# A change to a kernel

A Trainium2 kernel in raw Bass. Each change is traced through the code before it is run; then its result is given, and at the end why.

## The inputs

From the reference program:

~~~python
kernel_name = 'mk_cond_resid_d2_seqx_r4_fb6a28'
~~~

The reference program's inputs, by name, type and shape:

~~~text
x: float32 [4, 512, 256]
cond_1024: float32 [4, 256]
L0_cond_w_q: float32 [256, 256]
L0_cond_b_q: float32 [256]
L0_cond_w_k: float32 [256, 256]
L0_cond_b_k: float32 [256]
L0_cond_w_v: float32 [256, 256]
L0_cond_b_v: float32 [256]
L0_cond_w_o: float32 [256, 256]
L0_cond_b_o: float32 [256]
L0_cond_w_f1: float32 [256, 1024]
L0_cond_b_f1: float32 [1024]
L0_cond_w_f2: float32 [1024, 256]
L0_cond_b_f2: float32 [256]
L0_cond_w_ada: float32 [256, 1536]
L0_cond_b_ada: float32 [1536]
L1_cond_Wx: float32 [256, 1024]
L1_cond_Wh: float32 [256, 1024]
L1_cond_b: float32 [1024]
~~~

## The kernel

This version passes the check below. Parts that the changes do not touch are left out, as marked.

~~~python
import math
from contextlib import ExitStack
import numpy as np
import concourse.bass as bass
from concourse import mybir
F32 = mybir.dt.float32
F16 = mybir.dt.float16
I32 = mybir.dt.int32
ALU = mybir.AluOpType
ACT = mybir.ActivationFunctionType
AX = mybir.AxisListType
B, T, D, H, FF, P = 4, 512, 256, 16, 1024, 128
HD = D // H
KD = D // P
KF = FF // P
NB = T // P
NT = B * NB
HP = H // 2
GC = 4 * D // P
EPS, LN_EPS = 1e-7, 1e-6
MAX_TANH = float(np.float32(1.0 - 1e-5))
REACH = float(np.arctanh(np.float64(MAX_TANH)))
# ... lines 23 to 25 left out
TINY = 1e-30
# ... lines 27 to 29 left out
SERIES_BELOW = 0.01
class Chain:
    def __init__(self, eng, sem, held, per_round):
        self.eng, self.sem, self.held, self.per_round, self.base, self.n = eng, sem, held, per_round, 0, 0
    def round(self, number):
        self.base, self.n = (number - 1) * self.per_round, 0
    def link(self, ins):
        self.n += 1
# ... lines 38 to 76 stand in the diff
    ctx = ExitStack()
    with ctx:
        def sb(name, shape, dt=F32):
            return ctx.enter_context(nc.sbuf_tensor(name, shape, dt))
        def sem(name):
            return ctx.enter_context(nc.semaphore(name))
        wo = sb("wo", [P, KD, D])
        wf1 = sb("wf1", [P, KD, FF])
        wf2 = sb("wf2", [P, KF, D])
        wx = sb("wx", [P, KD, 4 * D])
        wh16 = sb("wh16", [P, 2, KD, 4 * D], F16)
        bo = sb("bo", [P, D])
        bf1c = sb("bf1c", [P, KF])
        bf2 = sb("bf2", [P, D])
        blc = sb("blc", [P, GC])
        blc2 = sb("blc2", [P, GC])
        badac = sb("badac", [P, 6 * KD])
        ident = sb("ident", [P, P])
        ident16 = sb("ident16", [P, P], F16)
        ones = sb("ones", [P, P])
        adac = sb("adac", [P, 6 * KD, B])
        rows = sb("rows", [P, 4, D])
        cst = sb("cst", [P, 3, NT])
        big1 = sb("big1", [P, 8])
        sc = sb("sc", [P, NUMBERS])
        unit = sb("unit", [P, GC])
        h0c = sb("h0c", [P, GC, B])
# ... lines 104 to 108 left out
        mv1 = sb("mv1", [P, 2])
# ... lines 110 to 113 left out
        oT = sb("oT", [P, 2, KD, NB, B, RING])
# ... lines 115 to 120 left out
        uo = sb("uo", [P, 2, D])
        osq = sb("osq", [P, D])
        oS = sb("oS", [P, D])
# ... lines 124 to 130 stand in the diff
        wqkv = place[:, 0:1536].rearrange("p (k a d) -> p k a d", k=KD, a=3)
# ... lines 132 to 138 stand in the diff
        xn = sb("xn", [P, D])
        uT = sb("uT", [P, 2, KD, P])
        usq = sb("usq", [P, KD, P])
        wh = oT[:, :, :, :, :, :].rearrange("p a k w b t -> p (a k w b t)").rearrange("p (k n) -> p k n", k=KD)
        v32 = osq[:].rearrange("p (h e) -> p h e", h=H)
# ... lines 144 to 162 left out
        pV, pM, pP = bank[2], bank[3], bank[4]
        def half_words(i):
            return bank[i].bitcast(F16)
        names = """achain ada_s adap c0t c0t_s consts dinit gp gp_s h0_s h0p held hsc
            l_A l_F l_O l_c l_cc l_gA l_gF l_gO l_hi l_hs l_ig l_init l_lo l_oU l_tA l_tC l_tF l_tO l_x0
            ld_b ld_c ld_h ld_w ld_x0 ld_x1 ld_x2 ld_x3 ld_r0 ld_r1 ld_r2 ln1 ln1z lnr o_d0 o_d1 o_s o_T
# ... lines 169 to 175 stand in the diff
            eng.wait_ge(s[name], value)
            eng.sem_inc(s["held"], 1)
        at = {}
        def num(name, w=1):
            if name not in at:
                at[name] = (sum(v[1] for v in at.values()), w)
                assert sum(v[1] for v in at.values()) <= NUMBERS
# ... lines 183 to 188 stand in the diff
            g = nc.gpsimd
            a, b, c = num(f"a{w}", w), num(f"b{w}", w), num(f"c{w}", w)
            nc_, nd = num(f"nc{w}", w), num(f"nd{w}", w)
            ch.link(g.tensor_tensor(a, m, m, ALU.mult))
            ch.link(g.tensor_tensor(b, a, var, ALU.add))
            ch.link(g.tensor_scalar(nsq, b, float(D), None, ALU.mult))
            power(ch, a, nsq, HALF_UP, w)
            ch.link(g.tensor_scalar(nd, a, EPS, None, ALU.max))
            ch.link(g.tensor_scalar(nc_, nd, MAX_TANH, None, ALU.min))
            ch.link(g.tensor_scalar(a, nc_, 1.0, None, ALU.add))
            ch.link(g.tensor_scalar(b, nc_, -1.0, 1.0, ALU.mult, ALU.add))
            power(ch, c, b, DOWN, w)
            g.tensor_tensor(num(f"z{w}", w), a, c, ALU.mult).then_inc(done, 1)
        def to_norm(ch, w, m, var, k_out, km_out, done, km_out_scaled=True):
            g = nc.gpsimd
            a, b, c = num(f"a{w}", w), num(f"b{w}", w), num(f"c{w}", w)
            nc_, nd, lam, L = num(f"nc{w}", w), num(f"nd{w}", w), num(f"lam{w}", w), num(f"L{w}", w)
            n2, ser = num(f"n2{w}", w), num(f"ser{w}", w)
            power(ch, a, nd, DOWN, w)
            ch.link(g.tensor_tensor(b, L, a, ALU.mult))
            ch.link(g.tensor_scalar(lam, b, 0.5, None, ALU.mult))
            ch.link(g.tensor_tensor(n2, nc_, nc_, ALU.mult))
            ch.link(g.tensor_scalar(ser, n2, 1.0 / 9, 1.0 / 7, ALU.mult, ALU.add))
            for term in (1.0 / 5, 1.0 / 3, 1.0):
                ch.link(g.tensor_tensor(a, ser, n2, ALU.mult))
                ch.link(g.tensor_scalar(ser, a, term, None, ALU.add))
            ch.link(g.tensor_scalar(c, n2, SERIES_BELOW, None, ALU.is_lt))
            ch.link(g.tensor_tensor(a, ser, lam, ALU.subtract))
            ch.link(g.tensor_tensor(b, a, c, ALU.mult))
            ch.link(g.tensor_tensor(a, lam, b, ALU.add))
            ch.link(g.tensor_tensor(b, a, a, ALU.mult))
            ch.link(g.tensor_tensor(c, b, var, ALU.mult))
            ch.link(g.tensor_scalar(b, c, LN_EPS, None, ALU.add))
            power(ch, c, b, HALF_DOWN, w)
            ch.link(g.tensor_tensor(b, a, c, ALU.mult))
            ch.link(g.tensor_tensor(a, b, m, ALU.mult))
            ch.link(g.tensor_copy(k_out, b))
            g.tensor_scalar(km_out, a if km_out_scaled else m, -1.0, None, ALU.mult).then_inc(done, 1)
        def clip(ch, dst, nsq, w, a, b, done=None):
            g = nc.gpsimd
            ch.link(g.tensor_scalar(a, nsq, TINY, None, ALU.max))
            power(ch, b, a, HALF_DOWN, w)
            last = g.tensor_scalar(dst, b, REACH, 1.0, ALU.mult, ALU.min)
            if done is None:
# ... lines 233 to 238 stand in the diff
        def gate_cols(which, r):
            bk, g0, n = GATE_BANKS[which]
            return bk[:, r * n * B * 2:(r + 1) * n * B * 2].rearrange("p (c e) -> p c e", e=2)
        WLOADS = 9
        W1 = 2 * HD + 1
        def x_of(n):
# ... lines 245 to 251 stand in the diff
            sp.dma_start(c0, cond).then_inc(s["ld_c"], 16)
            for j in range(NB):
# ... lines 254 to 256 left out
            sp.dma_start(wo[:], w_o.rearrange("(k p) n -> p k n", p=P)).then_inc(s["ld_w"], 16)
            sp.dma_start(wf1[:], w_f1.rearrange("(k p) n -> p k n", p=P)).then_inc(s["ld_w"], 16)
            sp.dma_start(wf2[:], w_f2.rearrange("(k p) n -> p k n", p=P)).then_inc(s["ld_w"], 16)
            sp.dma_start(wx[:], w_x.rearrange("(k p) n -> p k n", p=P)).then_inc(s["ld_w"], 16)
            sp.dma_start(bf1c[:], b_f1.rearrange("(c p) -> p c", p=P), allow_slow_non_contiguous=True).then_inc(s["ld_w"], 16)
            sp.dma_start(blc[:], b_l.rearrange("(c p) -> p c", p=P), allow_slow_non_contiguous=True).then_inc(s["ld_w"], 16)
            def load_rows(n):
                for b in range(B):
                    sp.dma_start(xr[RING * b:RING * (b + 1), n % 3, :], x[b, RING * n:RING * (n + 1), :]).then_inc(s[f"ld_r{n % 3}"], 16)
# ... lines 266 to 277 left out
        def _(pool):
# ... lines 279 to 317 left out
            def merged(k, r):
                F = lambda name: num(name, 2 * H)[:, k % 2 * H:(k % 2 + 1) * H]
                if r == 2:
# ... lines 321 to 324 left out
                    g.tensor_scalar(num("smn", H), num("ssn", H), REACH * REACH, None, ALU.min).then_inc(s["m_mn"], 1)
# ... lines 326 to 328 left out
                    ch.link(g.tensor_tensor(num("fd", H), num("fr", H), F("rd"), ALU.mult))
                if r == 4:
                    hold(pool, "m_now", k + 1)
                    ch.link(g.tensor_scalar(one("nown"), one("now"), 1.0 / (HEAD * HEAD), None, ALU.mult))
                    clip(ch, one("sow"), one("nown"), 1, one("cam"), one("cbm"))
                    ch.link(g.tensor_scalar(num("fe", H), num("fd", H), one("sow"), None, ALU.mult))
# ... lines 335 to 399 stand in the diff
        def _(pe):
            mm, tr = nc.tensor.matmul, nc.tensor.transpose
# ... lines 402 to 413 left out
            tr(bank[6][0:1, 0:P], big1[:, 2:3], ident[:]).then_inc(s["wmax"], 1)
            pe.wait_ge(s["pk"], 2)
            mm(bank[6][:, 256:257], ones[0:1, :], big1[0:1, 4:5], start=True, stop=True).then_inc(s["wmax"], 1)
# ... lines 417 to 468 left out
            def scores(m):
                k, h = m // H, m % H
                j, b, hp, half = k // B, k % B, h // 2, h % 2
# ... lines 472 to 488 left out
            def attention(t):
                if t - 5 in HEAD_AT:
                    weighted(HEAD_AT[t - 5])
                if t in HEAD_AT:
                    scores(HEAD_AT[t])
            def wait_pM(use, n):
# ... lines 495 to 576 stand in the diff
                    cols = gate_cols(which, r)[:, c * B:(c + 1) * B, :]
                    for kc in range(KD):
                        for half in range(2):
                            last = mm(cols, wh16[:, half, kc, (g0 + c) * P:(g0 + c + 1) * P], hl[:, :, kc, :, 2].rearrange("p e b -> p b e"),
                                      start=False, stop=c == w - 1 and kc == KD - 1 and half == 1, skip_group_check=True)
                return last
            def step(i):
# ... lines 584 to 586 left out
                gate_products(0, i % ROUND).then_inc(s["l_A"], 1)
                gate_products(1, i % ROUND).then_inc(s["l_F"], 1)
                gate_products(2, i % ROUND).then_inc(s["l_O"], 1)
            def out_rows(n):
                pe.wait_ge(s["l_hs"], RING * (n + 1))
                wait_pM("out", n)
# ... lines 593 to 613 stand in the diff
                    mm(pF[:, D:2 * D], ident16[:], zeros[:], start=False, stop=False, skip_group_check=True)
            for t in range(FIRST, T):
                if t >= 0:
                    step(t)
                pieces(t, attention, merged, post, out_rows)
# ... lines 619 to 622 left out
        def _(act):
            A = nc.scalar.activation
# ... lines 625 to 627 left out
            for i, bias in enumerate((b_q, b_k, b_v)):
                act.dma_start(bqkv[:, i, :], bias.partition_broadcast(P)).then_inc(s["ld_b"], 16)
            act.dma_start(bo[:], b_o.partition_broadcast(P)).then_inc(s["ld_b"], 16)
            act.dma_start(bf2[:], b_f2.partition_broadcast(P)).then_inc(s["ld_b"], 16)
            for i, part in enumerate((2, 5, 4, 3)):
                act.dma_start(rows[:, i, :], b_ada[part * D:(part + 1) * D].partition_broadcast(P)).then_inc(s["ld_b"], 16)
# ... lines 634 to 636 left out
            def norm_x(k, b, first):
                if not first:
                    act.wait_ge(s["p_xT"], k)
                A(xn[:], xin[:, bass.ds(k, 1), :].rearrange("p o d -> p (o d)") if not first else xin[:, 0, :], ACT.Identity,
                  scale=kap[:, bass.ds(k, 1)] if not first else kap[:, 0:1],
                  bias=kmn[:, bass.ds(k, 1)] if not first else kmn[:, 0:1]).then_inc(s["p_xn"], 1)
                act.wait_ge(s["p_xT"], k + 1)
                for c in range(KD):
                    last = A(uT[:, 0, c, :], bank[0][:, c * P:(c + 1) * P], ACT.Identity,
                             scale=adac[:, KD + c, bass.ds(b, 1)] if not first else adac[:, KD + c, 0:1],
                             bias=adac[:, c, bass.ds(b, 1)] if not first else adac[:, c, 0:1])
# ... lines 648 to 672 left out
            def attention(t):
                if t - 1 in HEAD_AT:
# ... lines 675 to 677 left out
                    A(weights[:, m % 4, 0, :], bank[m % 2], ACT.Exp, scale=1.0 / (math.sqrt(HD) * QK_UP * QK_UP)).then_inc(s["t_e"], 1)
                if t in HEAD_AT:
# ... lines 680 to 683 left out
                    A(w32[:, m % 4, :], bank[m % 2], ACT.Exp, scale=1.0 / (math.sqrt(HD) * QK_UP * QK_UP)).then_inc(s["t_E"], 1)
            def merged(k, r):
                if r == 1:
                    act.wait_ge(s["t_u"], 2 * k + 2)
# ... lines 688 to 769 stand in the diff
                A(tA[:], gA[:], ACT.Tanh, scale=down).then_inc(s["l_tA"], 1)
                act.wait_ge(s["l_gF"], m)
                A(cmul[:, :, 1], gF[:], ACT.Tanh, scale=down).then_inc(s["l_tF"], 1)
                act.wait_ge(s["l_gO"], m)
                A(tO[:], gO[:], ACT.Tanh, scale=down).then_inc(s["l_tO"], 1)
                act.wait_ge(s["l_c"], m)
                A(tC, cnew[:, :, 2], ACT.Tanh, scale=0.5).then_inc(s["l_tC"], 1)
# ... lines 777 to 781 left out
        def _(v):
# ... lines 783 to 806 left out
            def link(ins):
                nonlocal nv
                nv += 1
                ins.then_inc(s["vchain"], 1)
                v.wait_ge(s["vchain"], nv)
# ... lines 812 to 910 left out
            def attention(t):
# ... lines 912 to 915 left out
                if m % 8 == 7:
                    k, at_ = m // H, m % H // 8 * 8
# ... lines 918 to 922 left out
                    d.reciprocal(num("rd", 2 * H)[:, k % 2 * H + at_:k % 2 * H + at_ + 8], two[:, :, HD]).then_inc(s["t_rd"], 1)
                    halves = bass.AP(two.tensor, two.offset, [two.ap[0], [W1, 8], [1, HD], [HD + 1, 2]])
                    d.tensor_reduce(uo[:, k % 2, at_ * HD:(at_ + 8) * HD].rearrange("p (h e) -> p h e", e=HD), halves,
                                    axis=AX.X, op=ALU.add).then_inc(s["t_u"], 1)
            def merged(k, r):
                by_head = lambda t: t.rearrange("p (h e) -> p h e", e=HD)
                if r == 2:
# ... lines 930 to 932 left out
                    d.tensor_reduce(num("ssh", H), by_head(osq[:]), axis=AX.X, op=ALU.add).then_inc(s["m_ss"], 1)
                if r == 4:
                    v.wait_ge(s["m_mn"], k + 1)
                    d.tensor_reduce(one("now"), num("smn", H), axis=AX.X, op=ALU.add).then_inc(s["m_now"], 1)
                if r == 7:
                    v.wait_ge(s["m_F"], k + 1)
                    if k >= 1:
                        v.wait_ge(s["m_oT"], k)
# ... lines 941 to 966 stand in the diff
                    v.wait_ge(s["n_km"], n + 1)
# ... lines 968 to 994 stand in the diff
                v.wait_ge(s["l_A"], m)
                d.tensor_reduce(gA[:], gate_cols(0, i % ROUND), axis=AX.X, op=ALU.add).then_inc(s["l_gA"], 1)
                v.wait_ge(s["l_F"], m)
                d.tensor_reduce(gF[:], gate_cols(1, i % ROUND), axis=AX.X, op=ALU.add).then_inc(s["l_gF"], 1)
                v.wait_ge(s["l_O"], m)
                d.tensor_reduce(gO[:], gate_cols(2, i % ROUND), axis=AX.X, op=ALU.add).then_inc(s["l_gO"], 1)
                v.wait_ge(s["l_tA"], m)
                d.scalar_tensor_tensor(cadd[:, :, 2], tA[:, 0:8], 1.0, tA[:, 8:16], ALU.add, ALU.mult).then_inc(s["l_ig"], 1)
                v.wait_ge(s["l_ig"], m)
                v.wait_ge(s["l_tF"], m)
                d.tensor_tensor_scan(cnew[:].rearrange("p c e -> p (c e)"), cmul[:].rearrange("p c e -> p (c e)"),
                                     cadd[:].rearrange("p c e -> p (c e)"), 0.0, ALU.mult, ALU.add).then_inc(s["l_c"], 1)
                v.wait_ge(s["l_tO"], m)
                d.tensor_scalar(oU, tO[:], 1.0, 0.5 * H_UP, ALU.add, ALU.mult).then_inc(s["l_oU"], 1)
# ... lines 1009 to 1013 left out
                d.tensor_tensor_scan(lo3, ot3[:].rearrange("p c e -> p (c e)"), hi3, 0.0, ALU.mult, ALU.subtract).then_inc(s["l_lo"], 1)
                d.tensor_copy(cadd[:, :, 0:2], cnew[:, :, 2:3].to_broadcast([P, KD * B, 2])).then_inc(s["l_cc"], 1)
                n = i // RING
                d.tensor_tensor(hs[:, n % 2, :, :, i % RING], by_k(oU), by_k(tC), ALU.mult).then_inc(s["l_hs"], 1)
            def out_rows(n):
# ... lines 1019 to 1021 left out
                d.scalar_tensor_tensor(ot[n % 2], pM[:, 0:D], 1.0 / H_UP, X_of(n), ALU.mult, ALU.add).then_inc(s["o_s"], 1)
            v.wait_ge(s["p_kT"], NT + 1)
# ... lines 1024 to 1032 stand in the diff
            out_rows(NT - 1)
_INS = ["x", "cond_1024"] + [f"L0_cond_{n}" for n in ("w_q", "b_q", "w_k", "b_k", "w_v", "b_v", "w_o", "b_o", "w_f1", "b_f1",
                                                        "w_f2", "b_f2", "w_ada", "b_ada")] + ["L1_cond_Wx", "L1_cond_Wh", "L1_cond_b"]
# ... lines 1036 to 1050 left out
~~~

## The check

Each version is built for the chip and then run in the instruction-level simulator with its race detector on. The run must end, and the outputs must be finite and agree with the reference within bounds. A version can fail by a data race, a semaphore race, a deadlock, NaN or inf, wrong values, a read of memory that it has not written, or a refusal by the build. The simulator fills memory that was never written with NaN and refuses most reads of bytes that still belong to an earlier tile.

## Change 1, to the kernel above

~~~diff
--- before.py
+++ after.py
@@ -38,39 +38,48 @@
         ins.then_inc(self.sem, 1)
         self.eng.wait_ge(self.sem, self.base + self.n)
         self.eng.sem_inc(self.held, 1)
+    def send(self, ins):
+        self.n += 1
+        ins.then_inc(self.sem, 1)
     def full(self):
         assert self.n == self.per_round, (self.n, self.per_round)
 NUMBERS = 800
-FIRST = -126
-PAUSE = 48
+FIRST = -147
+PAUSE = 65
+ROW_TILE = 64
+SETTLE = 12
 HEADS = B * NB * H
 RING = 32
 ROUND = 16
 LN2 = math.log(2.0)
-LIGHT, HEAVY, EARLY = 3000, 3600, 1300
+WF1_AT = (26, 27, 28, 29, 30, 31, 33, 34)
+WF2_AT = (35, 36, 37, 42, 42, 43, 43, 44)
+GATES_AT = (57, 58, 59, 60, 61, 62, 63, 63)
+WANTED, EARLY = 2900, 1300
 def head_slot(n):
     block = n // (B * H)
     i = n % (B * H)
-    return (FIRST + i, i, 64 + 2 * i, 192 + 2 * i)[block]
+    return (FIRST + i, FIRST + B * H + 4 + i, 19 + 2 * i, 147 + 2 * i)[block]
 def merged_slot(k):
     return head_slot(H * k + H - 1) + 6
 HEAD_AT = {head_slot(n): n for n in range(HEADS)}
-PM_READ = {"merged": "m_oc", "rows": "n_n1", "norm": "n_nfc", "out": "o_s"}
+PM_READ = {"merged": ("m_oc", 1), "rows": ("n_v", 1), "norm": ("n_nfc", 1), "gates": ("n_xc", GC), "out": ("o_s", 1)}
 PM_ORDER = [use for slot, rank, use in sorted(
-    [(merged_slot(k) + 8, 0, ("merged", k)) for k in range(NT)] +
-    [(RING * n - PAUSE, 2, ("rows", n)) for n in range(NT)] +
-    [(RING * n - PAUSE + 30, 1, ("norm", n)) for n in range(NT)] +
-    [(RING * n + RING + 1, 3, ("out", n)) for n in range(NT)])]
+    [(merged_slot(k) + SETTLE, 0, ("merged", k)) for k in range(NT)] +
+    [(RING * n - PAUSE + 1, 2, ("rows", n)) for n in range(NT)] +
+    [(RING * n - PAUSE + 38, 1, ("norm", n)) for n in range(NT)] +
+    [(RING * n - PAUSE + 57, 1, ("gates", n)) for n in range(NT)] +
+    [(RING * n + RING + 4, 3, ("out", n)) for n in range(NT)])]
 def pieces(g, attention, merged, post, out):
     attention(g)
     for k in range(NT):
-        if 0 <= g - merged_slot(k) <= 8:
+        if 0 <= g - merged_slot(k) <= SETTLE:
             merged(k, g - merged_slot(k))
     newest = (g + PAUSE) // RING
     for n in (newest - 1, newest):
-        if 0 <= n < NT and g + PAUSE - RING * n < PAUSE:
+        if 0 <= n < NT and g + PAUSE - RING * n < ROW_TILE:
             post(n, g + PAUSE - RING * n)
-    if g > RING and g % RING == 1:
+    if g > RING and g % RING == 4:
         out(g // RING - 1)
 def bass_hyperbolic_block_then_lstm(nc, x, cond, w_q, b_q, w_k, b_k, w_v, b_v, w_o, b_o, w_f1, b_f1, w_f2, b_f2,
                                     w_ada, b_ada, w_x, w_h, b_l, out):
@@ -124,7 +133,7 @@
         wada = qTs[:, 0:6].rearrange("p n h t -> p (n h t)").bitcast(F32).rearrange("p (k n) -> p k n", k=KD)
         arena = sb("arena", [P, (NT + 1) * D])
         xin = arena[:].rearrange("p (t d) -> p t d", d=D)
-        xw = arena[:, 0:2 * RING * GC * B].rearrange("p (t g b) -> p t g b", g=GC, b=B)
+        xw = arena[:, 0:2 * RING * GC * B].rearrange("p (g b t) -> p g b t", g=GC, b=B)
         fT = arena[:, 2048:3072].rearrange("p (c t) -> p c t", c=KF)
         fsq = arena[:, 3072:4096].rearrange("p (c t) -> p c t", c=KF)
         place = sb("place", [P, 3584])
@@ -132,7 +141,7 @@
         bqkv = place[:, 1536:2304].rearrange("p (a d) -> p a d", a=3)
         lin = place[:, 2304:3072].rearrange("p (a d) -> p a d", a=3)
         qk = place[:, 3072:3584].rearrange("p (a d) -> p a d", a=2)
-        gaA, gaB, a2, un, spare, trA, trB, trC, trD, XTf, ot0, ot1 = (place[:, i * D:(i + 1) * D] for i in range(12))
+        gaA, gaB, a2, un, spare, trA, trB, trC, trD, XTf, ot0, ot1, vA = (place[:, i * D:(i + 1) * D] for i in range(13))
         ot = (ot0, ot1)
         XT = XTf.rearrange("p (k t) -> p k t", k=KD)
         tmp = sb("tmp", [P, FF])
@@ -169,7 +178,7 @@
             p_ct p_f p_fq p_h p_h2 p_hk p_hq p_kT p_kc p_lin p_ln p_mm p_n p_ns p_q p_qT p_qc p_qk p_r p_s1 p_s2 p_sq p_ss p_su
             p_uT p_usq p_v p_vh p_vl p_xT p_xn pchain pk st1 vchain wmax
             t_S t_E t_e t_l t_AV t_rd t_u m_sq m_ss m_mn m_now m_F m_oS m_oT m_oc
-            n_wo n_n1 n_xq n_ga n_n2 n_xa n_ar n_th n_ab n_w n_x2 n_s6 n_st n_z n_zi n_y n_E n_km n_u0 n_un n_nu n_su n_us n_uT n_uc
+            n_wo n_v n_n1 n_xq n_ga n_n2 n_xa n_ar n_th n_ab n_w n_x2 n_s6 n_st n_z n_zi n_y n_E n_km n_u0 n_un n_nu n_su n_us n_uT n_uc
             n_f n_fc n_fsq n_f2 n_nf n_nfc n_sf n_a2 n_ga2 n_n3 n_xa2 n_ar2 n_th2 n_ab2 n_x3 n_X n_XT n_Xc n_g n_xc""".split()
         s = {n: sem("s_" + n) for n in names}
         def hold(eng, name, value):
@@ -183,6 +192,7 @@
             o, w = at[name]
             return sc[:, o:o + w]
         HALF_DOWN, HALF_UP, DOWN = 0, 1, 2
+        one = lambda name: num(name, 1)
         def power(ch, dst, src, which, w):
             ch.link(nc.gpsimd.tensor_tensor(dst, src, cst[:, which, 0:w], ALU.pow))
         def to_ratio(ch, w, m, var, nsq, done):
@@ -233,6 +243,41 @@
                 ch.link(last)
             else:
                 last.then_inc(done, 1)
+        def row_ratio(ch, n):
+            g = nc.gpsimd
+            m, var, nsq = mv1[:, 0:1], mv1[:, 1:2], one(f"x2q{n % 2}")
+            ch.link(g.tensor_scalar(one("tb"), m, m, var, ALU.mult, ALU.add))
+            ch.link(g.tensor_scalar(nsq, one("tb"), float(D), None, ALU.mult))
+            power(ch, one("ta"), nsq, HALF_UP, 1)
+            ch.send(g.tensor_scalar(one("nd1"), one("ta"), EPS, None, ALU.max))
+            ch.link(g.tensor_scalar(one("nc1"), one("ta"), EPS, MAX_TANH, ALU.max, ALU.min))
+            ch.link(g.tensor_scalar(one("tb"), one("nc1"), -1.0, 1.0, ALU.mult, ALU.add))
+            power(ch, one("tc"), one("tb"), DOWN, 1)
+            g.tensor_scalar(one("z1"), one("nc1"), 1.0, one("tc"), ALU.add, ALU.mult).then_inc(s["n_z"], 1)
+        def row_series(ch):
+            g = nc.gpsimd
+            ch.send(g.tensor_scalar(one("z2"), one("z1"), 2.0, None, ALU.mult))
+            ch.send(g.tensor_tensor(one("ndi"), one("nd1"), cst[:, DOWN, 0:1], ALU.pow))
+            ch.send(g.tensor_scalar(one("negm"), mv1[:, 0:1], -1.0, None, ALU.mult))
+            ch.send(g.tensor_copy(one("varn"), mv1[:, 1:2]))
+            ch.link(g.tensor_tensor(one("nn"), one("nc1"), one("nc1"), ALU.mult))
+            ch.send(g.tensor_scalar(one("small"), one("nn"), SERIES_BELOW, None, ALU.is_lt))
+            ch.link(g.tensor_scalar(one("ser"), one("nn"), 1.0 / 9, 1.0 / 7, ALU.mult, ALU.add))
+            for term in (1.0 / 5, 1.0 / 3, 1.0):
+                ch.link(g.tensor_scalar(one("ser"), one("ser"), one("nn"), term, ALU.mult, ALU.add))
+        def row_scale(ch, done):
+            g = nc.gpsimd
+            ch.send(g.tensor_scalar(one("la"), one("lE"), -2.0, one("z2"), ALU.mult, ALU.add))
+            ch.link(g.tensor_tensor(one("lb"), one("z1"), one("lE"), ALU.add))
+            power(ch, one("lc"), one("lb"), DOWN, 1)
+            ch.link(g.tensor_scalar(one("L1"), one("la"), one("lc"), one("ly"), ALU.mult, ALU.add))
+            ch.link(g.tensor_scalar(one("lam"), one("L1"), one("ndi"), 0.5, ALU.mult, ALU.mult))
+            ch.link(g.tensor_tensor(one("ta"), one("ser"), one("lam"), ALU.subtract))
+            ch.link(g.tensor_scalar(one("lamf"), one("ta"), one("small"), one("lam"), ALU.mult, ALU.add))
+            ch.link(g.tensor_tensor(one("tb"), one("lamf"), one("lamf"), ALU.mult))
+            ch.link(g.tensor_scalar(one("tc"), one("tb"), one("varn"), LN_EPS, ALU.mult, ALU.add))
+            power(ch, one("ta"), one("tc"), HALF_DOWN, 1)
+            g.tensor_tensor(one("kapn"), one("lamf"), one("ta"), ALU.mult).then_inc(done, 1)
         CHUNK = (0, 1, 6, 7, 2, 3, 4, 5)
         UNIT = (0.5,) * 2 + (1.0,) * 2 + (0.5,) * 4
         GATE_BANKS = ((pA, 0, 4), (pF, 4, 2), (pO, 6, 2))
@@ -245,7 +290,6 @@
             return xr[:, n % 3, :]
         def X_of(n):
             return X[:, n % 3, :]
-        one = lambda name: num(name, 1)
         block = ctx.enter_context(nc.Block())
         @block.sync
         def _(sp):
@@ -335,65 +379,59 @@
                     g.tensor_scalar(num("F", H), num("fe", H), 1.0 / HEAD, None, ALU.mult).then_inc(s["m_F"], 1)
             def mobius_arg(ch, p, done):
                 N = lambda name: one(name + p)
-                clip(ch, N("s1"), N("n1"), 1, N("ca"), N("cb"))
-                ch.link(g.tensor_scalar(N("ca"), N("n2"), TINY, None, ALU.max))
-                power(ch, N("n2i"), N("ca"), HALF_DOWN, 1)
-                ch.link(g.tensor_tensor(N("cb"), N("ca"), N("n2i"), ALU.mult))
-                g.tensor_tensor(N("ar"), N("cb"), N("s1"), ALU.mult).then_inc(s[done], 1)
+                ch.send(g.tensor_scalar(N("ca"), N("n1"), TINY, None, ALU.max))
+                ch.link(g.tensor_scalar(N("cd"), N("n2"), TINY, None, ALU.max))
+                ch.send(g.tensor_tensor(N("cb"), N("ca"), cst[:, HALF_DOWN, 0:1], ALU.pow))
+                ch.link(g.tensor_tensor(N("n2i"), N("cd"), cst[:, HALF_DOWN, 0:1], ALU.pow))
+                ch.link(g.tensor_scalar(N("s1"), N("cb"), REACH, 1.0, ALU.mult, ALU.min))
+                g.tensor_scalar(N("ar"), N("cd"), N("n2i"), N("s1"), ALU.mult, ALU.mult).then_inc(s[done], 1)
             def mobius_factors(ch, p, nsq_x, done):
                 N = lambda name: one(name + p)
+                ch.send(g.tensor_scalar(N("nb"), nsq_x, -1.0, 1.0, ALU.mult, ALU.add))
+                ch.send(g.tensor_tensor(N("y2"), N("th"), N("th"), ALU.mult))
                 ch.link(g.tensor_tensor(N("fac"), N("th"), N("n2i"), ALU.mult))
-                ch.link(g.tensor_tensor(N("y2"), N("th"), N("th"), ALU.mult))
-                ch.link(g.tensor_tensor(N("xy"), N("fac"), N("xa"), ALU.mult))
-                ch.link(g.tensor_scalar(N("cc"), N("xy"), 2.0, 1.0, ALU.mult, ALU.add))
-                ch.link(g.tensor_tensor(N("cd"), N("cc"), N("y2"), ALU.add))
-                ch.link(g.tensor_tensor(N("ca"), nsq_x, N("y2"), ALU.mult))
-                ch.link(g.tensor_tensor(N("cb"), N("ca"), N("cc"), ALU.add))
-                ch.link(g.tensor_scalar(N("ca"), N("cb"), EPS, None, ALU.max))
-                power(ch, N("den"), N("ca"), DOWN, 1)
-                ch.link(g.tensor_tensor(N("al"), N("cd"), N("den"), ALU.mult))
-                ch.link(g.tensor_scalar(N("cb"), nsq_x, -1.0, 1.0, ALU.mult, ALU.add))
-                ch.link(g.tensor_tensor(N("cc"), N("cb"), N("fac"), ALU.mult))
-                g.tensor_tensor(N("be"), N("cc"), N("den"), ALU.mult).then_inc(s[done], 1)
+                ch.link(g.tensor_scalar(N("xy"), N("xa"), 2.0, N("fac"), ALU.mult, ALU.mult))
+                ch.send(g.tensor_scalar(N("cu"), N("y2"), 1.0, N("xy"), ALU.add, ALU.add))
+                ch.link(g.tensor_scalar(N("cv"), N("y2"), nsq_x, N("xy"), ALU.mult, ALU.add))
+                ch.link(g.tensor_scalar(N("cw"), N("cv"), 1.0, EPS, ALU.add, ALU.max))
+                power(ch, N("den"), N("cw"), DOWN, 1)
+                g.tensor_tensor(N("al"), N("cu"), N("den"), ALU.mult).then_inc(s[done], 1)
+                g.tensor_scalar(N("be"), N("fac"), N("nb"), N("den"), ALU.mult, ALU.mult).then_inc(s[done], 1)
             def post(n, r):
-                if r == 1:
+                if r == 5:
                     hold(pool, "n_n1", n + 1)
                     hold(pool, "n_n2", n + 1)
                     mobius_arg(ch, "A", "n_ar")
-                if r == 4:
+                if r == 7:
                     hold(pool, "n_xa", n + 1)
                     hold(pool, "n_xq", n + 1)
                     hold(pool, "n_th", n + 1)
                     mobius_factors(ch, "A", one("xq"), "n_ab")
-                if r == 8:
+                if r == 12:
                     hold(pool, "n_st", n + 1)
-                    to_ratio(ch, 1, mv1[:, 0:1], mv1[:, 1:2], one("x2q"), s["n_z"])
-                if r == 10:
+                    row_ratio(ch, n)
+                    hold(pool, "n_z", n + 1)
+                    row_series(ch)
+                if r == 15:
                     hold(pool, "n_zi", n + 1)
                     g.tensor_scalar(one("ly"), one("zi"), LN2 / 2.0 ** 23, -LN2 * (127.0 - 0.043), ALU.mult, ALU.add).then_inc(s["n_y"], 1)
-                if r == 12:
+                if r == 17:
                     hold(pool, "n_y", n + 1)
                     hold(pool, "n_E", n + 1)
-                    ch.link(g.tensor_tensor(one("la"), one("z1"), one("lE"), ALU.subtract))
-                    ch.link(g.tensor_tensor(one("lb"), one("z1"), one("lE"), ALU.add))
-                    power(ch, one("lc"), one("lb"), DOWN, 1)
-                    ch.link(g.tensor_tensor(one("lb"), one("la"), one("lc"), ALU.mult))
-                    ch.link(g.tensor_scalar(one("la"), one("lb"), 2.0, None, ALU.mult))
-                    ch.link(g.tensor_tensor(one("L1"), one("la"), one("ly"), ALU.add))
-                    to_norm(ch, 1, mv1[:, 0:1], mv1[:, 1:2], one("kapn"), one("negm"), s["n_km"], km_out_scaled=False)
-                if r == 21:
+                    row_scale(ch, s["n_km"])
+                if r == 23:
                     hold(pool, "n_nu", n + 1)
                     clip(ch, one("sun"), one("nun"), 1, one("cau"), one("cbu"), s["n_su"])
-                if r == 31:
+                if r == 42:
                     hold(pool, "n_nfc", n + 1)
                     clip(ch, one("sfn"), one("nfn"), 1, one("caf"), one("cbf"), s["n_sf"])
-                if r == 34:
+                if r == 48:
                     hold(pool, "n_n3", n + 1)
                     mobius_arg(ch, "B", "n_ar2")
-                if r == 37:
+                if r == 50:
                     hold(pool, "n_xa2", n + 1)
                     hold(pool, "n_th2", n + 1)
-                    mobius_factors(ch, "B", one("x2q"), "n_ab2")
+                    mobius_factors(ch, "B", one(f"x2q{n % 2}"), "n_ab2")
             for t in range(FIRST, T):
                 pieces(t, lambda t: None, merged, post, lambda n: None)
         @block.tensor
@@ -495,82 +533,85 @@
                 before = PM_ORDER.index((use, n)) - 1
                 if before >= 0:
                     kind, i = PM_ORDER[before]
-                    pe.wait_ge(s[PM_READ[kind]], i + 1)
+                    read, each = PM_READ[kind]
+                    pe.wait_ge(s[read], each * (i + 1))
             def merged(k, r):
-                if r == 8:
+                if r == SETTLE:
                     pe.wait_ge(s["m_oS"], k + 1)
                     wait_pM("merged", k)
                     for c in range(KD):
                         last = tr(pM[:, c * P:(c + 1) * P], oS[:, c * P:(c + 1) * P], ident[:])
                     last.then_inc(s["m_oT"], 1)
             def post(n, r):
-                if r == 0:
-                    pe.wait_ge(s["m_oc"], B * (n // B + 1))
-                    wait_pM("rows", n)
-                    for kc in range(KD):
-                        mm(pM[:, 0:D], oT[:, n // B % 2, kc, n % B, :, :].rearrange("p b t -> p (b t)"), wo[:, kc, :], start=kc == 0, stop=False,
-                           skip_group_check=True)
-                    mm(pM[:, 0:D], ones[0:1, :], bo[0:1, :], start=False, stop=True, skip_group_check=True).then_inc(s["n_wo"], 1)
-                if r == 24:
+                if r in (1, 2):
+                    kc = r - 1
+                    if kc == 0:
+                        pe.wait_ge(s["m_oc"], B * (n // B + 1))
+                        wait_pM("rows", n)
+                    last = mm(pM[:, 0:D], oT[:, n // B % 2, kc, n % B, :, :].rearrange("p b t -> p (b t)"), wo[:, kc, :], start=kc == 0, stop=kc == KD - 1,
+                              skip_group_check=True)
+                    if kc == KD - 1:
+                        last.then_inc(s["n_wo"], 1)
+                if r == 25:
                     pe.wait_ge(s["n_us"], n + 1)
                     if n >= 1:
-                        pe.wait_ge(s["n_xc"], 4 * n)
+                        pe.wait_ge(s["n_Xc"], n)
+                        pe.wait_ge(s["n_a2"], n)
                     for c in range(KD):
                         last = tr(pP[:, c * P:(c + 1) * P], un[:, c * P:(c + 1) * P], ident[:])
                     last.then_inc(s["n_uT"], 1)
-                if 25 <= r < 29:
-                    i = r - 25
+                if r in WF1_AT:
+                    c = WF1_AT.index(r)
                     pe.wait_ge(s["n_uc"], n + 1)
-                    if i > 0:
-                        pe.wait_ge(s["n_fc"], 4 * n + i)
-                    for c in (2 * i, 2 * i + 1):
-                        for kc in range(KD):
-                            last = mm(pP[:, c % 4 * P:(c % 4 + 1) * P], wf1[:, kc, c * P:(c + 1) * P], uT[:, 0, kc, :],
-                                      start=kc == 0, stop=kc == KD - 1, skip_group_check=True)
+                    if c > 0:
+                        pe.wait_ge(s["n_fc"], KF * n + c)
+                    for kc in range(KD):
+                        last = mm(pP[:, c % 4 * P:(c % 4 + 1) * P], wf1[:, kc, c * P:(c + 1) * P], uT[:, 0, kc, :],
+                                  start=kc == 0, stop=kc == KD - 1, skip_group_check=True)
                     last.then_inc(s["n_f"], 1)
-                if 29 <= r < 33:
-                    i = r - 29
-                    if i == 0:
-                        pe.wait_ge(s["n_fc"], 4 * n + 4)
-                    for kc in (2 * i, 2 * i + 1):
+                for kc in range(KF):
+                    if r == WF2_AT[kc]:
+                        if kc == 0:
+                            pe.wait_ge(s["n_fc"], KF * n + KF)
                         last = mm(pP[:, 0:D], fT[:, kc, :], wf2[:, kc, :], start=kc == 0, stop=kc == KF - 1, skip_group_check=True)
-                    if i == 3:
-                        last.then_inc(s["n_f2"], 1)
-                if r in (30, 31):
-                    if r == 30:
-                        pe.wait_ge(s["n_fsq"], 2 * n + 2)
+                        if kc == KF - 1:
+                            last.then_inc(s["n_f2"], 1)
+                if 38 <= r < 42:
+                    if r == 38:
                         wait_pM("norm", n)
-                    for c in range(4 * (r - 30), 4 * (r - 30) + 4):
+                    pe.wait_ge(s["n_fsq"], 2 * n + 1 + (r - 38) // 2)
+                    for c in (2 * (r - 38), 2 * (r - 38) + 1):
                         last = mm(pM[:, 0:1], fsq[:, c, :], ones[:, 0:1], start=c == 0, stop=c == KF - 1, skip_group_check=True)
-                    if r == 31:
+                    if r == 41:
                         last.then_inc(s["n_nf"], 1)
-                if r == 41:
+                if r == 56:
                     pe.wait_ge(s["n_X"], n + 1)
                     for c in range(KD):
                         last = tr(pP[:, c * P:(c + 1) * P], X_of(n)[:, c * P:(c + 1) * P], ident[:])
                     last.then_inc(s["n_XT"], 1)
-                if 42 <= r < 46:
-                    i = r - 42
-                    pe.wait_ge(s["n_Xc"], n + 1)
-                    if i > 0:
-                        pe.wait_ge(s["n_xc"], 4 * n + i)
-                    for gi in (2 * i, 2 * i + 1):
+                for gi in range(GC):
+                    if r == GATES_AT[gi]:
+                        if gi == 0:
+                            pe.wait_ge(s["n_Xc"], n + 1)
+                            wait_pM("gates", n)
+                        else:
+                            pe.wait_ge(s["n_xc"], GC * n + gi)
                         c = CHUNK[gi]
                         for kc in range(KD):
-                            last = mm(pP[:, gi % 4 * P:(gi % 4 + 1) * P], wx[:, kc, c * P:(c + 1) * P], XT[:, kc, :],
+                            last = mm(pM[:, gi % 4 * P:(gi % 4 + 1) * P], wx[:, kc, c * P:(c + 1) * P], XT[:, kc, :],
                                       start=kc == 0, stop=kc == KD - 1, skip_group_check=True)
-                    last.then_inc(s["n_g"], 1)
+                        last.then_inc(s["n_g"], 1)
             def put_round(i):
                 n = i // RING
-                pe.wait_ge(s["n_xc"], 4 * n + 4)
+                pe.wait_ge(s["n_xc"], GC * n + GC)
                 if i == 0:
                     pe.wait_ge(s["l_x0"], 1)
                 at_ = i % (2 * RING)
                 for (bk, g0, w), read in zip(GATE_BANKS, ("l_gA", "l_gF", "l_gO")):
                     if i > 0:
                         pe.wait_ge(s[read], i)
-                    mm(bk[:, 0:ROUND * w * B * 2].rearrange("p (t c e) -> p t c e", t=ROUND, e=2)[:, :, :, 0], ident[:],
-                       xw[:, at_:at_ + ROUND, g0:g0 + w, :].rearrange("p t g b -> p t (g b)"), start=True, stop=True, skip_group_check=True)
+                    mm(bk[:, 0:ROUND * w * B * 2].rearrange("p (t c e) -> p c t e", t=ROUND, e=2)[:, :, :, 0], ident[:],
+                       xw[:, g0:g0 + w, :, at_:at_ + ROUND].rearrange("p g b t -> p (g b) t"), start=True, stop=True, skip_group_check=True)
             def gate_products(which, r):
                 bk, g0, w = GATE_BANKS[which]
                 for c in range(w):
@@ -593,21 +634,24 @@
                 for kc in range(KD):
                     last = tr(pM[:, kc * P:(kc + 1) * P], hs[:, n % 2, kc, :, :].rearrange("p b t -> p (b t)"), ident[:])
                 last.then_inc(s["o_T"], 1)
-            def streamed(t):
-                cols = 256 * (t >= 0) + 264 * (t - 5 in HEAD_AT) + 512 * (t in HEAD_AT) + 256 * (t % RING == 1 and t > RING)
-                cols += 2048 * (t >= 0 and (t + 1) % ROUND == 0)
+            def beside(t):
+                cols, us = 264 * (t - 5 in HEAD_AT) + 512 * (t in HEAD_AT), 0.33 * (t - 5 in HEAD_AT) + 0.45 * (t in HEAD_AT)
+                cols, us = cols + 256 * (t % RING == 4 and t > RING), us + 0.25 * (t % RING == 4 and t > RING)
                 for k in range(NT):
-                    cols += 256 * (t - merged_slot(k) == 8)
+                    cols, us = cols + 256 * (t - merged_slot(k) == SETTLE), us + 0.25 * (t - merged_slot(k) == SETTLE)
                 for r in ((t + PAUSE) % RING, (t + PAUSE) % RING + RING):
-                    if r < PAUSE and 0 <= (t + PAUSE - r) // RING < NT:
-                        cols += 3072 * (r == 0) + 256 * (r in (24, 41)) + 2048 * (25 <= r < 33 or 42 <= r < 46)
-                return cols
+                    if r < ROW_TILE and 0 <= (t + PAUSE - r) // RING < NT:
+                        large = 1024 * ((r in (1, 2)) + (r in WF1_AT) + WF2_AT.count(r) + GATES_AT.count(r))
+                        cols, us = cols + large + 256 * (r in (25, 56)), us + large / 2100 + 0.25 * (r in (25, 56)) + 0.75 * (38 <= r < 42)
+                if t >= 0 and (t + 1) % ROUND == 0:
+                    cols, us = cols + 2048, us + 1.0
+                return cols, us
             def keep_busy(t):
-                cols = streamed(t)
-                wanted = LIGHT if cols < 2048 else HEAVY
-                if t < 0:
-                    wanted = EARLY if t in HEAD_AT else 0
-                count = max(0, -((cols - wanted) // D))
+                cols, us = beside(t)
+                if t >= 0:
+                    count = int(min((WANTED - 256 - cols) / D, (1.2 - us) * 2400 / D))
+                else:
+                    count = (EARLY - cols) // D if t in HEAD_AT else 0
                 if count > 0 and t >= 0:
                     pe.wait_ge(s["l_gF"], t + 1)
                 for i in range(count):
@@ -688,82 +732,81 @@
                     if k >= 1:
                         act.wait_ge(s["m_ss"], k)
                     A(osq[:], uo[:, k % 2, :], ACT.Square).then_inc(s["m_sq"], 1)
-                if r == 8:
+                if r == SETTLE:
                     act.wait_ge(s["m_oT"], k + 1)
                     j, b = k // B, k % B
                     if j >= 2:
                         act.wait_ge(s["n_wo"], B * (j - 1))
                     A(oT[:, j % 2, :, :, b, :], pM[:, 0:D].rearrange("p (c w t) -> p c w t", c=KD, t=RING), ACT.Copy).then_inc(s["m_oc"], 1)
             def post(n, r):
-                if r == 0:
+                if r == 2:
                     if n >= 1:
                         act.wait_ge(s["n_nu"], n)
+                        act.wait_ge(s["n_ab"], 2 * n)
                     act.wait_ge(s[f"ld_r{n % 3}"], 16 * B * (n // 3 + 1))
                     A(trB, x_of(n), ACT.Square, accum_out=one("xq")).then_inc(s["n_xq"], 1)
-                if r == 1:
-                    act.wait_ge(s["n_ga"], n + 1)
+                if r == 3:
+                    act.wait_ge(s["n_v"], n + 1)
                     if n >= 1:
                         act.wait_ge(s["n_n2"], n)
-                    A(trA, pM[:, 0:D], ACT.Square, accum_out=one("n1A")).then_inc(s["n_n1"], 1)
+                    A(trA, vA, ACT.Square, accum_out=one("n1A")).then_inc(s["n_n1"], 1)
+                if r == 4:
+                    act.wait_ge(s["n_ga"], n + 1)
                     act.wait_ge(s["n_n1"], n + 1)
                     A(trA, gaA, ACT.Square, accum_out=one("n2A")).then_inc(s["n_n2"], 1)
-                if r == 4:
+                if r == 6:
                     act.wait_ge(s["n_ar"], n + 1)
                     A(one("thA"), one("arA"), ACT.Tanh).then_inc(s["n_th"], 1)
-                if r == 7:
-                    act.wait_ge(s["n_ab"], n + 1)
+                if r == 9:
+                    act.wait_ge(s["n_ab"], 2 * n + 1)
                     if n >= 3:
                         act.wait_ge(s["o_s"], n - 2)
                     A(X_of(n), x_of(n), ACT.Copy, scale=one("alA")).then_inc(s["n_w"], 1)
-                if r == 12:
+                if r == 16:
                     act.wait_ge(s["n_y"], n + 1)
                     A(one("lE"), one("ly"), ACT.Exp).then_inc(s["n_E"], 1)
-                if r == 21:
+                if r == 22:
                     act.wait_ge(s["n_un"], n + 1)
                     act.wait_ge(s["n_xq"], n + 1)
                     A(trB, un, ACT.Square, accum_out=one("nun")).then_inc(s["n_nu"], 1)
-                if r == 23:
+                if r == 24:
                     act.wait_ge(s["n_su"], n + 1)
                     act.wait_ge(s["n_nu"], n + 1)
                     A(un, un, ACT.Copy, scale=one("sun")).then_inc(s["n_us"], 1)
-                if r == 24:
+                if r == 25:
                     act.wait_ge(s["n_uT"], n + 1)
                     A(uT[:, 0, :, :].rearrange("p c t -> p (c t)"), pP[:, 0:D], ACT.Copy).then_inc(s["n_uc"], 1)
-                if 25 <= r < 29:
-                    i = r - 25
-                    act.wait_ge(s["n_f"], 4 * n + i + 1)
-                    if n >= 1 and i == 0:
+                if r in WF1_AT:
+                    c = WF1_AT.index(r)
+                    act.wait_ge(s["n_f"], KF * n + c + 1)
+                    if n >= 1 and c == 0:
                         act.wait_ge(s["n_f2"], n)
-                    for c in (2 * i, 2 * i + 1):
-                        last = A(fT[:, c, :], pP[:, c % 4 * P:(c % 4 + 1) * P], ACT.Identity, bias=bf1c[:, c:c + 1])
-                    last.then_inc(s["n_fc"], 1)
-                if r in (27, 29):
-                    half = (r - 27) // 2
-                    act.wait_ge(s["n_fc"], 4 * n + 2 + 2 * half)
+                    A(fT[:, c, :], pP[:, c % 4 * P:(c % 4 + 1) * P], ACT.Identity, bias=bf1c[:, c:c + 1]).then_inc(s["n_fc"], 1)
+                if r in (37, 39):
+                    half = (r - 37) // 2
+                    act.wait_ge(s["n_fc"], KF * n + 4 + 4 * half)
                     if n >= 1:
                         act.wait_ge(s["n_nf"], n)
                     A(fsq[:, 4 * half:4 * half + 4, :], fT[:, 4 * half:4 * half + 4, :], ACT.Square).then_inc(s["n_fsq"], 1)
-                if r == 34:
+                if r == 45:
                     act.wait_ge(s["n_a2"], n + 1)
                     if n >= 1:
                         act.wait_ge(s["n_n3"], n)
                     A(trC, a2, ACT.Square, accum_out=one("n1B"))
+                if r == 46:
                     act.wait_ge(s["n_ga2"], n + 1)
                     A(trD, gaB, ACT.Square, accum_out=one("n2B")).then_inc(s["n_n3"], 1)
-                if r == 37:
+                if r == 49:
                     act.wait_ge(s["n_ar2"], n + 1)
                     A(one("thB"), one("arB"), ACT.Tanh).then_inc(s["n_th2"], 1)
-                if r == 41:
+                if r == 56:
                     act.wait_ge(s["n_XT"], n + 1)
                     A(XTf, pP[:, 0:D], ACT.Copy).then_inc(s["n_Xc"], 1)
-                if 42 <= r < 46:
-                    i = r - 42
-                    act.wait_ge(s["n_g"], 4 * n + i + 1)
-                    for gi in (2 * i, 2 * i + 1):
-                        last = A(xw[:, n % 2 * RING:(n % 2 + 1) * RING, gi, :].rearrange("p t b -> p b t"),
-                                 pP[:, gi % 4 * P:(gi % 4 + 1) * P].rearrange("p (b t) -> p b t", b=B),
-                                 ACT.Identity, scale=unit[:, gi:gi + 1], bias=blc2[:, gi:gi + 1])
-                    last.then_inc(s["n_xc"], 1)
+                for gi in range(GC):
+                    if r == GATES_AT[gi]:
+                        act.wait_ge(s["n_g"], GC * n + gi + 1)
+                        A(xw[:, gi, :, n % 2 * RING:(n % 2 + 1) * RING], pM[:, gi % 4 * P:(gi % 4 + 1) * P].rearrange("p (b t) -> p b t", b=B),
+                          ACT.Identity, scale=unit[:, gi:gi + 1], bias=blc2[:, gi:gi + 1]).then_inc(s["n_xc"], 1)
             def step(i):
                 m = i + 1
                 act.wait_ge(s["l_gA"], m)
@@ -941,26 +984,32 @@
                     d.tensor_tensor(by_head(oS[:]), by_head(uo[:, k % 2, :]), num("F", H).unsqueeze(2).to_broadcast([P, H, HD]),
                                     ALU.mult).then_inc(s["m_oS"], 1)
             def post(n, r):
-                if r == 0:
+                if r == 2:
                     v.wait_ge(s["n_wo"], n + 1)
                     if n >= 1:
+                        v.wait_ge(s["n_n1"], n)
+                    d.tensor_tensor(vA, pM[:, 0:D], bo[:], ALU.add).then_inc(s["n_v"], 1)
+                if r == 3:
+                    v.wait_ge(s["n_v"], n + 1)
+                    if n >= 1:
                         v.wait_ge(s["n_n2"], n)
-                    d.tensor_tensor(gaA, pM[:, 0:D], rows[:, 0, :], ALU.mult).then_inc(s["n_ga"], 1)
-                if r == 1:
+                    d.tensor_tensor(gaA, vA, rows[:, 0, :], ALU.mult).then_inc(s["n_ga"], 1)
+                if r == 4:
                     v.wait_ge(s[f"ld_r{n % 3}"], 16 * B * (n // 3 + 1))
                     v.wait_ge(s["n_ga"], n + 1)
                     if n >= 1:
                         v.wait_ge(s["n_xa"], n)
                     d.scalar_tensor_tensor(spare, x_of(n), 1.0, gaA, ALU.mult, ALU.mult, accum_out=one("xaA")).then_inc(s["n_xa"], 1)
-                if r == 7:
+                if r == 10:
                     v.wait_ge(s["n_w"], n + 1)
+                    v.wait_ge(s["n_ab"], 2 * n + 2)
                     d.scalar_tensor_tensor(X_of(n), gaA, one("beA"), X_of(n), ALU.mult, ALU.add).then_inc(s["n_x2"], 1)
-                if r == 8:
+                if r == 11:
                     v.wait_ge(s["n_x2"], n + 1)
                     d.bn_stats(mv6[:], X_of(n)).then_inc(s["n_s6"], 1)
                     v.wait_ge(s["n_s6"], n + 1)
                     d.bn_aggr(mv1[:], mv6[:]).then_inc(s["n_st"], 1)
-                if r == 10:
+                if r == 14:
                     v.wait_ge(s["n_z"], n + 1)
                     d.tensor_copy(one("zi"), one("z1").bitcast(I32)).then_inc(s["n_zi"], 1)
                 if r == 20:
@@ -968,27 +1017,33 @@
                     if n >= 1:
                         v.wait_ge(s["n_uT"], n)
                     d.scalar_tensor_tensor(un, X_of(n), one("negm"), rows[:, 2, :], ALU.add, ALU.mult).then_inc(s["n_u0"], 1)
+                if r == 21:
                     v.wait_ge(s["n_u0"], n + 1)
                     d.scalar_tensor_tensor(un, un, one("kapn"), rows[:, 3, :], ALU.mult, ALU.add).then_inc(s["n_un"], 1)
-                if r == 31:
+                if r == 41:
                     v.wait_ge(s["n_nf"], n + 1)
                     d.tensor_copy(one("nfn"), pM[:, 0:1]).then_inc(s["n_nfc"], 1)
-                if r == 33:
+                if r == 44:
                     v.wait_ge(s["n_f2"], n + 1)
                     v.wait_ge(s["n_sf"], n + 1)
                     if n >= 1:
                         v.wait_ge(s["n_n3"], n)
                     d.scalar_tensor_tensor(a2, pP[:, 0:D], one("sfn"), bf2[:], ALU.mult, ALU.add).then_inc(s["n_a2"], 1)
+                if r == 45:
                     v.wait_ge(s["n_a2"], n + 1)
                     d.tensor_tensor(gaB, a2, rows[:, 1, :], ALU.mult).then_inc(s["n_ga2"], 1)
-                if r == 34:
+                if r == 46:
                     v.wait_ge(s["n_ga2"], n + 1)
                     v.wait_ge(s["n_xa"], min(n + 2, NT))
+                    if n >= 1:
+                        v.wait_ge(s["n_ab2"], 2 * n)
                     d.scalar_tensor_tensor(spare, X_of(n), 1.0, gaB, ALU.mult, ALU.mult, accum_out=one("xaB")).then_inc(s["n_xa2"], 1)
-                if r == 40:
-                    v.wait_ge(s["n_ab2"], n + 1)
+                if r == 54:
+                    v.wait_ge(s["n_ab2"], 2 * n + 1)
                     d.scalar_tensor_tensor(X_of(n), X_of(n), one("alB"), x_of(n), ALU.mult, ALU.add).then_inc(s["n_x3"], 1)
+                if r == 55:
                     v.wait_ge(s["n_x3"], n + 1)
+                    v.wait_ge(s["n_ab2"], 2 * n + 2)
                     d.scalar_tensor_tensor(X_of(n), gaB, one("beB"), X_of(n), ALU.mult, ALU.add).then_inc(s["n_X"], 1)
             def step(i):
                 m = i + 1
@@ -1024,9 +1079,9 @@
             v.wait_ge(s["p_qT"], NT)
             for t in range(FIRST, T):
                 if t == 0:
-                    v.wait_ge(s["n_xc"], 4)
+                    v.wait_ge(s["n_xc"], GC)
                     v.wait_ge(s["h0_s"], 1)
-                    d.tensor_tensor(xw[:, 0], xw[:, 0], h0c[:], ALU.add).then_inc(s["l_x0"], 1)
+                    d.tensor_tensor(xw[:, :, :, 0], xw[:, :, :, 0], h0c[:], ALU.add).then_inc(s["l_x0"], 1)
                 if t >= 0:
                     step(t)
                 pieces(t, attention, merged, post, out_rows)
~~~

### Trace

1. Hunks in order.
   - `Chain.send` increments without waiting. `FIRST`, `PAUSE`, `ROW_TILE`, `SETTLE`, the slot tables, `PM_ORDER`/`PM_READ` and `pieces` are retimed.
   - `xw` becomes (g b t) over arena 0:2048. `vA` is `place` 3072:3328. Semaphore `n_v` is new and `one` moves up.
   - `row_ratio`, `row_series`, `row_scale` and both `mobius_*` are rewritten on Pool, with `x2q{n % 2}`; `n_ab` and `n_ab2` now count 2 per row.
   - PE: bias matmul dropped, per-chunk `n_f`, gates moved from pP to pM, new `put_round` layout, `keep_busy` counts.
   - ACT and VectorE: matching waits; the `xw[:, :, :, 0]` add.

2. Does `send` leave a read unordered? In `row_series`, four sends precede `ch.link(nn)`, whose wait is base+n and counts all of them. In `mobius_factors`, `nb` and `y2` are covered by the link on `fac`, and `cu` by the link on `cv`. `al` and `be` read only values that are linked or covered by these links. In `row_scale`, `la` is sent, `lb` linked, then `L1` reads `la`. Every increment is Pool's own, and a later count needs all earlier ones. Closed.

3. Is the arithmetic equal?
   - `xy` is now 2·xa·fac; `cu` = y2+1+xy and `cw` = max(y2·nsq+xy+1, EPS), matching old `cd` and the old clamp. `be` = fac·(1−nsq)·den.
   - `L1` = (2z−2lE)·lc+ly, `lamf` = (ser−lam)·small+lam, `kapn` = lamf·(lamf²·var+eps)^−½; `negm` = −m, as under `km_out_scaled=False`.
   - `vA` adds `bo` elementwise, replacing the ones-row matmul. Same values.

4. Who overwrites `x2q`? Row n reads it at r=50; row n+1 writes at its r=12, which is row n's r=44. That would clash in one slot, but parity gives two columns, and row n+2 writes at row n's r=76. `mv1` is rewritten at r=11 of row n+1, after VectorE waited `n_km` ≥ n+1. That count follows Pool's `negm` and `varn` copies. Closed by `n_km`.

5. Do pM uses interleave? Modulo 32, rows occupy 0–1, norm 5–8, gates 24–30, out 4. Merged transposes sit at head_slot(16k+15)+18.
   - k=0..3: −114, −98, −82, −66, before row 0 at −64.
   - k=4..7: −46, −30, −14, 2, giving 18, 2, 18, 2.
   - k=8..11: 67, 99, 131, 163; k=12..15: 195, 227, 259, 291; all give 3.

   None falls inside a multi-slot use. Order near zero: gates0 from −8 to −2, rows2 at 0, merged7 at 2, norm1 at 5. `rows2` waits `n_xc` ≥ 8·1. The ranks 0,1,2,3 match the emission order merged, older post, newer post, out. Closed by `each * (i + 1)`.

6. Gates share columns `gi % 4`: gi=4 reuses column 0. PE waits `n_xc` ≥ 8n+gi, so ACT has read every previous chunk before PE touches the bank, which also excludes a bank collision. At r=63 gi=6 and 7 run in sequence on both engines, so no cycle forms.

7. pP: row n transposes X at r=56, which is row n+1's r=24; row n+1 writes `un` there at r=25 after `n_Xc` ≥ n+1 and `n_a2` ≥ n+1. Chunks wait `n_fc` ≥ 8n+c. The wf2 group spans r 35–44, which is row n+1's r 3–12, with no other pP use. Norm goes to pM meanwhile. `a2` is read before `n_X`, which gates the r=56 transposes. Does fsq lag? r=38,39 need 2n+1 (ACT r=37); r=40,41 need 2n+2 (ACT r=39). Satisfied.

8. `vA` lies over `qk[:, 0]`, a region not overlaid before. Its first write needs `n_wo` ≥ 1, which needs `m_oc` from ACT, `m_oT` from PE, `m_oS` from VectorE and `m_F` from Pool. Each of those follows its engine's prologue, so old `qk` accesses are past. Rewrites wait `n_n1` ≥ n. `bo` is loaded on `ld_b` with `rows`; the wait is left out, but VectorE already reads `rows` and `bf2` from that semaphore. `place` needs 13·256 = 3328 of 3584 columns.

9. oT: row 4 starts at slot 64, merged7 at 2; row 8 at 192, merged11 at 163; row 12 at 320, merged15 at 291. Reuse: merged8 at 67 needs `n_wo` ≥ 4, met at slot 33; merged12 at 195 needs 8, met at 161. X_of(n) at 32n−56 needs out(n−3), issued at 32n−60.

10. `xw`: strides g=256, b=64, so (g b) merges; 8·4·64 = 2048. Output "p c t e" matches (g b),t; bank A uses 512 columns, F 256, as `gate_cols` expects. `put_round(32n)` needs `n_xc` ≥ 8n+8, produced by slot 32n−2. The slot-0 add is [P,8,4] against `h0c` [P,8,4], after `n_xc` ≥ 8. ACT rewrites a half only after a later PE `n_g`, following the PE reads in program order.

11. Other rewrites: `xq` waits `n_ab` ≥ 2n; `xaB` waits `n_ab2` ≥ 2n; `alB` needs 2n+1 and `beB` 2n+2. `gaA` waits `n_n2` ≥ n. `xaB` waits `n_xa` ≥ n+2, issued at row n's r=36. All stage waits point to an earlier slot, or to the same slot without a cycle.

12. Deciding lines left out: the SP loop for `load_rows` and stores, whose order matters since row n+3 now starts at 32n−−33 before out(n) at 32n+36.

13. Correction to step 12: row n+3 first needs its load at slot 32n+33. No printed line ties that load to out(n). The total of `num` against 800 cannot be formed either; net growth is about a dozen columns.

14. No printed line gives a fault. The riskiest new access is the gates' use of pM, closed by `PM_READ` with count `GC` and the per-chunk `n_xc` wait. The forecast is a pass, with the residual doubt on the unseen SP loop.

Verdict before the run: it passes the check (chance of passing: 80 in 100).

### Result

The version passed the check.

## Why change 1 passed

A near version deadlocked:

~~~text
DeadlockException: Deadlock detected!
simulate(): machine quiescent with 37 timeline(s) still parked — deadlock:
  core 0 I-1045: parked on SemWait { wait: SyncWait { sync_type: semaphore, id: 203, ant_name: Some("s_n_n1"), wait_mode: sem_ge_imm, wait_value: Some(3), wait_reg: None }, receive_overhead_ns: 8 }
  core 0 I-30056: parked on SemWait { wait: SyncWait { sync_type: semaphore, id: 199, ant_name: Some("s_m_oT"), wait_mode: sem_ge_imm, wait_value: Some(8), wait_reg: None }, receive_overhead_ns: 8 }
[cut]
~~~

From that version to this one:

~~~diff
--- before.py
+++ after.py
@@ -60,5 +60,5 @@
     block = n // (B * H)
     i = n % (B * H)
-    return (FIRST + i, FIRST + B * H + i, 19 + 2 * i, 147 + 2 * i)[block]
+    return (FIRST + i, FIRST + B * H + 4 + i, 19 + 2 * i, 147 + 2 * i)[block]
 def merged_slot(k):
     return head_slot(H * k + H - 1) + 6
~~~

The pass depends most on the order in which `pM` changes hands. `pieces` emits `merged` before `post`, and `wait_pM` makes each use wait for the full count of the use before it in `PM_ORDER`. With `return (FIRST + i, FIRST + B * H + 4 + i, ...)`, merged 7 lands at slot -79+63+6+12 = 2. That is after row 0's gates (slots -8 to -2) and after row 2's two matmuls (slots 0 and 1).

Without the `+ 4`, merged 7 sits at slot -2, the last gates slot. `PM_ORDER` puts it after gates 0, so TensorE waits for `n_xc` ≥ `GC` = 8. The matmuls for gates 6 and 7 (`GATES_AT` ends `63, 63`) come later in TensorE's own queue, in `post` of the same slot. `n_xc` therefore cannot reach 8.

The message fits. `s_m_oT` ≥ 8 is ScalarE's wait for merged 7. `s_n_n1` ≥ 3 is likely Pool's `hold` for row 2, starved behind the same stop. The TensorE wait itself is not in the printed part, so that link comes from the code. The rule comes from the code: a use of `pM` may not be emitted between the slots of the use it waits for.

On a chip. No chip run of this version is shown, and a pass in the simulator leaves that open.

The trace in hindsight. The forecast was right. Step 5 decided it: its merged slots, their residues modulo 32 and its rows 0–1, norm 5–8, gates 24–30 and out 4 all recount correctly, and "None falls inside a multi-slot use" is the property that the near version breaks.
Step 12 garbles its slot ("32n−−33"), which step 13 mends: the row's r=0 is slot 32n+31 and its first `x_of` read is slot 32n+33. There is no buffer conflict with out(n), since `out_rows` reads `X_of(n)` and the last read of `x_of(n)` is at r=54, slot 32n-11. The order in the SP loop can still matter: if the load of row n+3 stood behind a store that waits for out(n) at slot 32n+36, ScalarE and VectorE would wait for that load before out(n) could be computed.
Steps 8, 12 and 13 rest partly on left-out lines: the `ld_b` wait, the load loop and the `num` total. The passing run settles those doubts for the check.

To carry over. When slots that share one PSUM bank in a fixed order are retimed, compute every slot of each multi-slot use and check that no other use is emitted inside it, ties within a slot included. A wait for the full count there blocks the queue that must still produce it.
